# A change to a kernel

A Trainium2 kernel in raw Bass. Each change is traced through the code before it is run; then its result is given, and at the end why.

## The inputs

From the reference program:

~~~python
kernel_name = 'mk_hybrid_d2_jaxref_r8_4ea434'
~~~

The reference program's inputs, by name, type and shape:

~~~text
L0_attn_a_x: float32 [2, 1024, 128]
L0_attn_a_qkv_w: float32 [384, 128]
L0_attn_a_qkv_b: float32 [384]
L0_attn_a_out_w: float32 [128, 128]
L0_attn_a_out_b: float32 [128]
L0_attn_b_W_in: float32 [256, 128]
L0_attn_b_b_in: float32 [256]
L0_attn_b_W_s: float32 [128, 128]
L0_attn_b_b_s: float32 [128]
L0_attn_b_W_o: float32 [128, 128]
L0_attn_b_b_o: float32 [128]
L0_ffn_w_gate: int32 [384, 128]
L0_ffn_w_up: int32 [384, 128]
L0_ffn_w_down: int32 [128, 384]
L1_attn_a_W_q: float32 [128, 128]
L1_attn_a_W_k: float32 [128, 128]
L1_attn_a_W_v: float32 [128, 128]
L1_attn_a_W_o: float32 [128, 128]
L1_attn_a_W_down_kv: float32 [128, 32]
L1_attn_a_W_up_k: float32 [32, 128]
L1_attn_a_W_up_v: float32 [32, 128]
L1_attn_b_in_proj_w: float32 [560, 128]
L1_attn_b_conv_w: float32 [128, 1, 4]
L1_attn_b_conv_b: float32 [128]
L1_attn_b_out_proj_w: float32 [128, 144]
L1_attn_b_ln_g: float32 [128]
L1_attn_b_ln_b: float32 [128]
L1_attn_b_gn_g: float32 [128]
L1_attn_b_gn_b: float32 [128]
L1_attn_b_A_log: float32 [128, 16]
L1_attn_b_D: float32 [128]
L1_ffn_w1_w: float32 [512, 128]
L1_ffn_w1_s: float32 [512]
L1_ffn_w2_w: float32 [512, 128]
L1_ffn_w2_s: float32 [512]
L1_ffn_h1_w: float32 [512, 512]
L1_ffn_h1_s: float32 [512]
L1_ffn_h2_w: float32 [512, 512]
L1_ffn_h2_s: float32 [512]
L1_ffn_w3_w: float32 [128, 512]
L1_ffn_w3_s: float32 [128]
~~~

## The kernel

This version passes the check below. Parts that the changes do not touch are left out, as marked.

~~~python
from contextlib import ExitStack
import numpy as np
import concourse.bass as bass
from concourse import mybir
F32 = mybir.dt.float32
BF16 = mybir.dt.bfloat16
I32 = mybir.dt.int32
U8 = mybir.dt.uint8
ALU = mybir.AluOpType
ACT = mybir.ActivationFunctionType
AX_X = mybir.AxisListType.X
P = 128
B, S = 2, 1024
TOK = B * S
CH = 512
NCH = TOK // CH
H, HD = 16, 8
GH = 4
# ... lines 19 to 29 left out
NKT = S // P
LAMBDA = 0.01
KP = 48
# ... lines 33 to 39 left out
def shape_constants():
# ... lines 41 to 69 left out
    for half in range(2):
        neg[64 * half + KP:64 * half + KP + MROWS] = -1
# ... lines 72 to 81 left out
def build(nc, W, out):
    ctx = ExitStack()
    with ctx:
# ... lines 85 to 92 left out
        XP = sb("XP", [P, TOK])
        XR = sb("XR", [P, TOK])
# ... lines 95 to 180 left out
        def ln_pe(t, k, stage):
            src = XP if stage < 2 else XR
            for c, bank in enumerate(LN_BANKS[k]):
                if stage > 0:
                    t.wait_ge(x_ready, 2 + NCH * (stage - 1) + (c // 2 * 2 + 1 if stage == 2 else c))
                t.matmul(PS[:, bank, :], center[:], src[:, c * CH:(c + 1) * CH], start=True,
# ... lines 187 to 354 left out
        def a0_exp_act(a, n):
# ... lines 356 to 358 left out
            for half in range(2):
                a.wait_ge(a0_s, 2 * n + half + 1)
                nc.scalar.activation(E0[n % 2][:, 2 * half * m:2 * (half + 1) * m].rearrange("p (g q) -> p g q", g=2),
                                     PS[:, 2 * half:2 * half + 2, 0:m], ACT.Exp).then_inc(a0_s_free, 1)
# ... lines 363 to 407 left out
        def a0_mask_dve(v, n):
            c, w, q0, q1, m = window_of(n)
            window = windowf[:, q0:q1].rearrange("p (o q) -> p o q", o=1).broadcast_to((P, 2 * GH, q1 - q0))
            for half in range(2):
                e = queries(E0[n % 2][:, 2 * half * m:2 * (half + 1) * m], q1 - q0)
                v.wait_ge(a0_s_free, 2 * n + half + 1)
# ... lines 414 to 499 left out
        def f0_dve(v, use, natural):
# ... lines 501 to 506 left out
            def down(c, j):
                v.wait_ge(f0_y, NCH * use + c + 1)
                if natural:
                    dst = XR[:, bass.ds((c - j) * CH, S)].rearrange("p (a two) -> p a two", two=2)[:, :, j]
                    v.tensor_tensor(dst, PS[:, 4, :], XP[:, chunk(c)], ALU.add).then_inc(x_ready, 1)
# ... lines 512 to 539 left out
                    t.matmul(PS[:, c - 3, :], woT[:], HS[:, c - 3, :], start=True, stop=True).then_inc(b0_y, 1)
        def b0_act(a):
            for c in range(NCH + 1):
                if c < NCH:
                    a.wait_ge(b0_gv, c + 1)
                    nc.scalar.activation(GT[:, c, :], PS[:, 2 * c, :], ACT.Sigmoid, bias=bin_[:, 0:1]).then_inc(b0_gate, 1)
                if c >= 1:
                    a.wait_ge(b0_s, c)
                    nc.scalar.activation(SV[:, c - 1, :], PS[:, 2 * c - 1, :], ACT.Tanh, bias=bs_[:, 0:1]).then_inc(b0_sv, 1)
        def b0_dve(v):
            def scan(c):
                v.wait_ge(b0_gate, c + 1)
                v.tensor_scalar(SA[:, c, :], GT[:, c, :], -1.0, 1.0, ALU.mult, ALU.add).then_inc(b0_a, 1)
                v.wait_ge(b0_sv, c + 1)
                v.tensor_tensor(SBB[:, c, :], GT[:, c, :], SV[:, c, :], ALU.mult).then_inc(b0_b, 1)
                v.wait_ge(b0_a, c + 1)
                v.wait_ge(b0_b, c + 1)
                if c % 2 == 1:
                    v.wait_ge(b0_h, c)
                v.tensor_tensor_scan(HS[:, c, :], SA[:, c, :], SBB[:, c, :],
                                     0.0 if c % 2 == 0 else HS[:, c - 1, CH - 1:CH], ALU.mult, ALU.add).then_inc(b0_h, 1)
            def residual(c):
                x = slice(c * CH, (c + 1) * CH)
                v.wait_ge(b0_y, c + 1)
                v.scalar_tensor_tensor(out=XS[:, c, :], in0=PS[:, c, :], scalar=bo_[:, 0:1], in1=XN[:, x],
                                       op0=ALU.add, op1=ALU.add).then_inc(b0_t, 1)
                v.wait_ge(b0_t, c + 1)
                v.tensor_tensor(XR[:, x], XR[:, x], XS[:, c, :], ALU.add).then_inc(x_ready, 1)
            for c in range(NCH + 3):
                if c < NCH:
                    v.wait_ge(b0_gv, c + 1)
                    v.tensor_scalar(XV[:, c, :], PS[:, 2 * c + 1, :], bin_[:, 1:2], None, ALU.add).then_inc(b0_val, 1)
                if 1 <= c <= NCH:
                    scan(c - 1)
                if c >= 3:
                    residual(c - 3)
        arena_at[0] = 0
        ON = place([NGRP, S])
        assert arena_at[0] == PK_AT
        NSLOT = 4
        PK = place([NSLOT * 2, 2, 4, CH], BF16).rearrange("p (n e) f a t -> p n e f a t", e=2)
        VG = place([2, NKT, GH, 32])
        PT = place([2, GH, CH])
        RB = place([S])
        arena_at[0] = 0
        V32 = SQ, place([4, CH])
        pt_at = (place([4, 3, CH], BF16), PT.rearrange("p a g s -> p (a g s)").bitcast(BF16))
        SPL = pt_at[1][:, 0:4 * 3 * CH].rearrange("p (v k s) -> p v k s", v=4, k=3), pt_at[0]
        KV, LAT = place([CH]), place([CH])
        FALL, RISE = place([S]), place([S])
        STRIP = XP[:, 0:2 * S - P]
        RS = XP[:, 2 * S - P:2 * S - P + 32]
        JUNK = ffn0[:, 0:S].bitcast(BF16).rearrange("p (a b) -> p a b", a=2)
        MX = sb("MX", [P, 2, GH * NKT])
        MXD = sb("MXD", [P, GH * NKT])
        MH = sb("MH", [P, 2, 2, P], BF16)
        VT = XN[:].rearrange("p (t a g d) -> p t a g d", t=TOK // P, a=NG, g=GH)
        PIECE_ROWS = ((slice(0, 3), slice(4, 6), slice(3, 4)), (slice(2, 5), slice(1, 6, 4), slice(0, 1)))
        scr = nc.dram_tensor("scr", (2, B, P, KP // HD, 2, 2, CH), BF16).ap()
        scr_heads = scr.rearrange("s b (a g d) r f v t -> s (b a) g (d r) f (v t)", a=NG, g=GH)
        dscr = nc.dram_tensor("dscr", (NGRP, GH, S), F32).ap()
        rscr = nc.dram_tensor("rscr", (NGRP, GH, S), F32).ap()
        a1_qkv, a1_kv, a1_lat, a1_latc, a1_kr = sem("a1_qkv"), sem("a1_kv"), sem("a1_lat"), sem("a1_latc"), sem("a1_kr")
        a1_ver, a1_hi, a1_r1, a1_mid, a1_lo_free = sem("a1_ver"), sem("a1_hi"), sem("a1_r1"), sem("a1_mid"), sem("a1_lo_free")
        a1_v, a1_tab, a1_zero = sem("a1_v"), sem("a1_tab"), sem("a1_zero")
        a1_stored = sem("a1_stored_even"), sem("a1_stored_odd")
        pk_in = [[sem(f"pk_in{sl}{sub}") for sub in range(2)] for sl in range(NSLOT)]
        pk_m, p1_s, p1_free = sem("pk_m"), sem("p1_s"), sem("p1_free")
        m_c, m_t, m_h, m_l = sem("m_c"), sem("m_t"), sem("m_h"), sem("m_l")
        den_out, den_in, den_r, rec_out, rec_in, a1_nrm = (sem(f"a1_{x}") for x in (
            "den_out", "den_in", "den_r", "rec_out", "rec_in", "nrm"))
        dg_s, dg_fix, dg_m, dg_free = sem("dg_s"), sem("dg_fix"), sem("dg_m"), sem("dg_free")
        dg_even, a1_neg = sem("dg_even"), sem("a1_neg")
        s_s, s_free, pv_free, o_free, vg_in = sem("s_s"), sem("s_free"), sem("pv_free"), sem("o_free"), sem("vg_in")
        a1_bc, a1_inv, a1_y, a1_vg0 = sem("a1_bc"), sem("a1_inv"), sem("a1_y"), sem("a1_vg0")
        a1_sum, a1_rs = sem("a1_sum"), sem("a1_rs")
        SCALE = 1.0 / float(np.sqrt(P))
        NT1 = GH * NKT
        NS = 2 * NKT
        PACKS = 2
# ... lines 620 to 626 stand in the diff
        def row0(g):
            return 64 * (g % 2)
        def packed(n, g, v, cols, rows):
            hf = cols.start // CH
            cols = slice(cols.start - hf * CH, cols.stop - hf * CH)
            return PK[row0(g):row0(g) + rows, n % NSLOT, v // 2, hf, g // 2 * 2 + v % 2, cols]
        def key_tile(s):
            hf, i = divmod(s, NKT)
            return NKT // 2 * (hf if i % 2 == 0 else 1 - hf) + i // 2
        def is_diag(T):
            return T % 2 == 0
        DECAYED = (5, 0, 6, 3)
        def a1_prep_pe(t):
            wait_loads(t, 3)
            for c in range(NCH):
                x = XN[:, c * CH:(c + 1) * CH]
                t.wait_ge(ln_free, ln_count(4, c))
                if c > 0:
                    t.wait_ge(a1_r1, 4 * c - 2)
                t.matmul(PS[:, 0, :], wqkv1[:, 0:P], x, start=True, stop=True)
                t.matmul(PS[:, 1, :], wqkv1[:, P:2 * P], x, start=True, stop=False)
                t.matmul(PS[:, 1, :], wqkv1[:, 2 * P:3 * P], x, start=False, stop=True).then_inc(a1_qkv, 1)
                t.wait_ge(a1_kv, c + 1)
                if c == 0:
                    t.wait_ge(ln_log, NCH * 5)
                t.matmul(PS[:, 2, :], wlow[:, 0:P], KV, start=True, stop=True).then_inc(a1_lat, 1)
                t.wait_ge(a1_latc, c + 1)
                t.wait_ge(ln_free, ln_count(4, NCH - 1))
                t.wait_ge(a1_v, c + 1)
                if c > 0:
                    t.wait_ge(a1_r1, 4 * c)
                t.matmul(PS[:, 3, :], wlow[:, P:2 * P], LAT, start=True, stop=True)
                for w in range(CH // P):
                    mm = t.matmul(PS[:, 4, w * P:(w + 1) * P], LAT[:, w * P:(w + 1) * P], wlow[:, 2 * P:3 * P],
                                  start=True, stop=True, skip_group_check=True)
                mm.then_inc(a1_kr, 1)
        def a1_prep_act(a):
            wait_loads(a, 3)
            nc.scalar.copy(negb[:], negrow[:]).then_inc(a1_neg, 1)
            nc.scalar.copy(trib[:], tri[:]).then_inc(a1_neg, 1)
            def take_kv(c):
                a.wait_ge(a1_qkv, c + 1)
                nc.scalar.copy(KV, PS[:, 1, :]).then_inc(a1_kv, 1)
            def take_latent(c):
                a.wait_ge(a1_lat, c + 1)
                nc.scalar.copy(LAT, PS[:, 2, :]).then_inc(a1_latc, 1)
            def split(c):
                if c > 1:
                    a.wait_ge(a1_stored[c % 2], STORES)
                for v in range(4):
                    a.wait_ge(a1_ver, 4 * c + v + 1)
                    nc.scalar.copy(SPL[c % 2][:, v, 0, :], PS[:, DECAYED[v], :]).then_inc(a1_hi, 1)
                if c + 1 < NCH:
                    take_kv(c + 1)
                    take_latent(c + 1)
                for v in range(4):
                    a.wait_ge(a1_r1, 4 * c + v + 1)
                    nc.scalar.copy(SPL[c % 2][:, v, 1, :], V32[c % 2][:, v, :]).then_inc(a1_mid, 1)
            take_kv(0)
            take_latent(0)
            for c in range(NCH):
                split(c)
        def a1_prep_dve(v):
            v.wait_ge(a1_tab, 48)
            v.wait_ge(ln_free, ln_count(4, NCH - 1))
            with v.Fori(0, B) as b:
                for j in range(2):
                    c = b * 2 + j
                    v.wait_ge(a1_qkv, c + 1)
                    for n, tab in ((0, FALL), (1, RISE), (2, RISE), (3, FALL)):
                        if n == 2:
                            v.wait_ge(a1_kr, c + 1)
                        v.scalar_tensor_tensor(out=PS[:, DECAYED[n], :], in0=PS[:, 0 if n < 2 else 3, :],
                                               scalar=SCALE if n < 2 else 1.0, in1=tab[:, j * CH:(j + 1) * CH],
                                               op0=ALU.mult, op1=ALU.mult).then_inc(a1_ver, 1)
                    def rest(n):
                        v.wait_ge(a1_hi, 4 * c + n + 1)
                        v.wait_ge(a1_lo_free, 4 * c + n + 1)
                        v.tensor_tensor(V32[j][:, n, :], PS[:, DECAYED[n], :], SPL[j][:, n, 0, :], ALU.subtract).then_inc(a1_r1, 1)
                    rest(0)
# ... lines 707 to 710 left out
        def a1_minus_ones(g):
            g.wait_ge(x_ready, 1 + NCH)
            g.wait_ge(a0_qz, GH * NCH)
            for i, r in enumerate((32, 96)):
                rows = PK[r:r + KP + MROWS - 32, :, 1, :, :, :].rearrange("p n f a t -> p n (f a t)")
                nc.gpsimd.memset(rows, -1.0).then_inc(a1_zero, 1)
                g.wait_ge(a1_zero, i + 1)
        def a1_ones(g):
            nc.gpsimd.memset(VG[:, :, :, :, :].rearrange("p a k g d -> p (a k g d)"), 0.0).then_inc(a1_vg0, 1)
            g.wait_ge(a1_vg0, 1)
            for sl in range(2):
                nc.gpsimd.memset(VG[:, sl, :, :, HD:HD + 1], 1.0).then_inc(a1_vg0, 1)
            nc.gpsimd.memset(RB, 1.0).then_inc(a1_vg0, 1)
            g.wait_ge(a1_vg0, 4)
        def a1_prep_pool(g):
            with g.Fori(0, NCH // 2) as i:
                for j in range(2):
                    for v in range(4):
                        g.wait_ge(a1_mid, 4 * (i * 2 + j) + v + 1)
                        nc.gpsimd.tensor_tensor(SPL[j][:, v, 2, :], V32[j][:, v, :], SPL[j][:, v, 1, :],
                                                ALU.subtract).then_inc(a1_lo_free, 1)
        def a1_pool(g):
            a1_prep_pool(g)
            g.wait_ge(a1_v, 1 + NCH)
            g.wait_ge(a1_vg0, 4)
            def values(n):
                b, a_ = divmod(n, NG)
                if n >= 2:
                    g.wait_ge(pv_free, NS * (n - 1))
                src = VT[:, b * NKT:(b + 1) * NKT, a_, :, :]
                nc.gpsimd.tensor_copy(VG[:, n % 2, :, :, 0:HD], src).then_inc(vg_in, 1)
            def normalize(n):
                g.wait_ge(rec_in, 64 * (n + 1))
                nc.gpsimd.tensor_tensor(ON[:, n, :], ON[:, n, :], RB, ALU.mult).then_inc(a1_nrm, 1)
            values(0)
            values(1)
            for n in range(NGRP - 1):
                if n + 2 < NGRP:
                    values(n + 2)
                normalize(n)
        def max_row(g, q):
            return NTH * (q // KH) + 8 * (g % 2) + KH * (g // 2) + q % KH
        def maxima_at(j):
            return NKT * j - (LEAD - NTH) // 2
        def unit_of(u):
            m, k = divmod(u, NT1)
            hf, k = divmod(k, NTH)
            pair, k = divmod(k, 2 * KH)
            return m, 2 * pair + 1 - k % 2, KH * hf + k // 2
        P1_PAIRS = (4, 6)
        def unit_pe(t, u, half):
            m, g, q = unit_of(u)
            bank = P1_PAIRS[u % 2] + half
            if half == 0:
                if u >= 2:
                    t.wait_ge(p1_free, u - 1)
                if q == 0:
                    t.wait_ge(pk_in[m % NSLOT][g // 2], 2 * 16 * PACKS * (m // NSLOT + 1))
            edge = P * (q + 1)
            lo, hi = half * CH, (half + 1) * CH
            for v, k0, k1 in ((0, lo, min(hi, edge)), (1, max(lo, edge), hi)):
                if k0 < k1:
                    mm = t.matmul(PS[:, bank, k0 - lo:k1 - lo], packed(m, g, v, slice(q * P, (q + 1) * P), KP),
                                  packed(m, g, 2 + v, slice(k0, k1), KP), start=True, stop=True, skip_group_check=True)
            if half == 1:
                mm.then_inc(p1_s, 1)
        def unit_dve(v, u):
            m, g, q = unit_of(u)
            bank = P1_PAIRS[u % 2]
            v.wait_ge(p1_s, u + 1)
            at = S - P - q * P
            v.tensor_tensor_reduce(JUNK[:, u % 2, :], PS[:, bank:bank + 2, :].rearrange("p a b -> p (a b)"),
                                   STRIP[:, at:at + S], 1.0, -3.0e38, ALU.mult, ALU.max,
                                   MX[:, m % 2, max_row(g, q):max_row(g, q) + 1]).then_inc(p1_free, 1)
        def maxima_pe(t, j):
            t.wait_ge(m_c, j + 1)
            if j > 0:
                t.wait_ge(dg_free, (maxima_at(j) + 1) // 2)
            t.transpose(PS[0:2 * NTH, D_BANK, 0:P], MXD[:], ident[:]).then_inc(m_t, 1)
        def both_sides_dve(v, j):
            m, hf = divmod(j, 2)
            src = MX[:, m % 2, NTH * hf:NTH * (hf + 1)].rearrange("p (h v q) -> p h v q", h=GH, v=1).broadcast_to((P, GH, 2, KH))
            v.wait_ge(p1_free, NTH * (j + 1))
# ... lines 794 to 800 stand in the diff
            v.wait_ge(m_h, j + 1)
            v.tensor_tensor(MH[rows, j % 2, 1, :], PS[rows, D_BANK, 0:P], MH[rows, j % 2, 0, :],
                            ALU.subtract).then_inc(m_l, 1)
        def layout(T):
            hf, kt = T % NS // NKT, key_tile(T % NS)
            if not is_diag(T):
                return ((1 if hf * CH < kt * P else 0, 0, 0, CH),), (0, CH), None, ((0, CH, 0),)
            r = kt % 4
            return (
                (((0, P, P, CH),), (P, CH), 0, ((0, CH, 0),)),
                (((0, 0, 2 * P, CH), (1, 2 * P, 0, P)), (0, 3 * P), 3 * P, ((0, 2 * P, 2 * P), (2 * P, CH, 0))),
                (((0, P, 3 * P, CH), (1, 2 * P, 0, 2 * P)), (P, CH), 0, ((0, 2 * P, 2 * P), (2 * P, CH, 0))),
                (((1, 0, 0, 3 * P),), (0, 3 * P), 3 * P, ((0, CH, 0),)),
            )[r]
        def diag_pe(t, T, heads):
            n, kt, d = T // NS, key_tile(T % NS), T // 2
            cols = slice(kt * P, (kt + 1) * P)
            if heads[0] == HEADS[0]:
                if d > 0:
                    t.wait_ge(dg_free, d)
                t.wait_ge(m_l, sum(maxima_at(j) < T for j in range(2 * NGRP)))
            else:
                t.wait_ge(dg_even, 2 * d + 1)
            for g in heads:
                mm = t.matmul(PS[:, D_BANK, g * P:(g + 1) * P], packed(n, g, 2, cols, KP), packed(n, g, 0, cols, KP),
                              start=(g == 0), stop=False, skip_group_check=True)
            mm.then_inc(dg_even if heads[0] == HEADS[0] else dg_s, 1)
        def diag_max_pe(t, T, heads):
            n, kt, d = T // NS, key_tile(T % NS), T // 2
            cols = slice(kt * P, (kt + 1) * P)
            if heads[0] == HEADS[0]:
                t.wait_ge(dg_fix, d + 1)
            else:
                t.wait_ge(dg_even, 2 * d + 2)
            for g in heads:
                mm = t.matmul(PS[:, D_BANK, g * P:(g + 1) * P], negb[row0(g):row0(g) + KP + MROWS, :],
                              packed(n, g, 0, cols, KP + MROWS), start=False, stop=True, skip_group_check=True)
            mm.then_inc(dg_even if heads[0] == HEADS[0] else dg_m, 1)
        def score_head(T, i):
            return i if T >= RING else HEADS[i]
        def score_bank(T, i):
            return S_BANKS[i if T >= RING else i % 2]
        def scores_pe(t, T, i):
            n, s = divmod(T, NS)
            kt, hf, g, e = key_tile(s), s // NKT, score_head(T, i), GH * T + i
            if T == RING and i >= 2:
                t.wait_ge(p1_free, NUNIT)
            elif e >= 2:
                t.wait_ge(s_free, e - (3 if T > RING else 1))
            for v, at, a_, b_ in layout(T)[0]:
                mm = t.matmul(PS[:, score_bank(T, i), at:at + b_ - a_],
                              packed(n, g, 2 + v, slice(kt * P, (kt + 1) * P), KP + MROWS),
                              packed(n, g, v, slice(hf * CH + a_, hf * CH + b_), KP + MROWS),
                              start=True, stop=True, skip_group_check=True)
            mm.then_inc(s_s, 1)
        def value_halves(T):
            (a0_, b0_, q0_), *rest = layout(T)[3]
            parts = ((a0_, b0_, q0_),) + tuple(rest) if rest else ((0, CH // 2, 0), (CH // 2, CH, CH // 2))
            last = layout(T)[2]
            return parts if last is None or last >= CH // 2 else parts[::-1]
        def pv_pe(t, T, half):
            n, s = divmod(T, NS)
            hf, kt = s // NKT, key_tile(s)
            if half == 0:
                t.wait_ge(s_free, GH * (T + 1))
                if s % NKT == 0 and T > 0:
                    t.wait_ge(o_free, 2 * n + hf)
            elif is_diag(T):
                t.wait_ge(dg_free, T // 2 + 1)
            a_, b_, q = value_halves(T)[half]
            for g in range(GH):
                mm = t.matmul(PS[32 * g:32 * g + 32, O_BANK, q:q + b_ - a_], VG[:, n % 2, kt, g, :],
                              PT[:, T % 2, g, a_:b_], start=(s % NKT == 0), stop=(s % NKT == NKT - 1),
                              skip_group_check=True)
            if half == 1:
                mm.then_inc(pv_free, 1)
        def exp_act(a, T, i):
            e = GH * T + i
            a0_, a1_ = layout(T)[1]
            a.wait_ge(s_s, e + 1)
            nc.scalar.activation(PT[:, T % 2, score_head(T, i), a0_:a1_], PS[:, score_bank(T, i), a0_:a1_], ACT.Exp
                                 ).then_inc(s_free, 1)
        def diag_exp_act(a, T):
            at = layout(T)[2]
            a.wait_ge(dg_m, T // 2 + 1)
            nc.scalar.activation(PT[:, T % 2, :, at:at + P], PS[:, D_BANK, :].rearrange("p (g q) -> p g q", g=GH),
                                 ACT.Exp).then_inc(dg_free, 1)
        def half_out(a, n, hf):
            a.wait_ge(pv_free, NS * n + NKT * (hf + 1))
            nc.scalar.copy(ON[:, n, hf * CH:(hf + 1) * CH], PS[:, O_BANK, :]).then_inc(o_free, 1)
        def fix_dve(v, T):
            v.wait_ge(dg_s, T // 2 + 1)
            v.tensor_tensor(PS[:, D_BANK, :], PS[:, D_BANK, :], fixT[:], ALU.mult).then_inc(dg_fix, 1)
        A1_OUT = (6, 7, 6, 4)
        A1_SUM = {2: 7, 3: 0}
        LAST = NG - 1
        def output(c, a):
            return ON[:, c // 2 * NG + a, c % 2 * CH:(c % 2 + 1) * CH]
        def project_pe(t, c, a):
            if c // 2 * NG + a < NGRP - 1:
                t.wait_ge(a1_nrm, c // 2 * NG + a + 1)
            else:
                t.wait_ge(a1_inv, c - 1)
            mm = t.matmul(PS[:, A1_OUT[c], :], wo1[:, a * P:(a + 1) * P], output(c, a), start=(a == 0), stop=(a == LAST))
            if a == LAST:
                mm.then_inc(a1_y, 1)
        def last_sums_pe(t, c):
            if c == 2:
                t.wait_ge(ln_free, 1 + late_count(LN5[0], 1))
            t.wait_ge(o_free, 2 * NGRP + c - 3)
            t.matmul(PS[:, A1_SUM[c], :], denspread[:], output(c, LAST), start=True, stop=True).then_inc(a1_sum, 1)
        def last_inverse_act(a, c):
            if c == 2:
                a.wait_ge(p1_free, NUNIT)
            a.wait_ge(a1_sum, c - 1)
            nc.scalar.activation(SQ[:, c, :], PS[:, A1_SUM[c], :], ACT.Ln).then_inc(a1_rs, 1)
            a.wait_ge(a1_rs, c - 1)
            nc.scalar.activation(SQ[:, c, :], SQ[:, c, :], ACT.Exp, scale=-1.0).then_inc(a1_bc, 1)
        def last_norm_dve(v, c):
            v.wait_ge(a1_bc, c - 1)
            v.tensor_tensor(output(c, LAST), output(c, LAST), SQ[:, c, :], ALU.mult).then_inc(a1_inv, 1)
        def a1_residual_dve(v, c):
            v.wait_ge(a1_y, c + 1)
            x = XR[:, c * CH:(c + 1) * CH]
# ... lines 925 to 933 stand in the diff
                t.matmul(PS[:, bank, 0:2 * P], ident[:], w1T[:, 0:2 * P], start=True, stop=True)
        def a1_pe(t):
            a1_prep_pe(t)
            idle_pe(t, 18, 7)
            t.wait_ge(a1_v, 1 + NCH)
            t.wait_ge(a1_r1, 4 * NCH)
            for u in range(LEAD):
                unit_pe(t, u, 0)
                unit_pe(t, u, 1)
                idle_pe(t, 1, O_BANK)
                if u == NTH + 1:
                    maxima_pe(t, 0)
            diag_pe(t, 0, HEADS[0:2])
            diag_pe(t, 0, HEADS[2:4])
            t.wait_ge(a1_neg, 2)
            for T in range(NSTEP):
                n, s = divmod(T, NS)
                u = LEAD + 2 * T
                turn = TURNS.get(T)
                def unit(k, half):
                    if u < NUNIT:
                        unit_pe(t, u + k, half)
                def diag(heads):
                    if is_diag(T):
                        diag_max_pe(t, T, heads)
# ... lines 959 to 965 stand in the diff
                def block(heads):
                    if after_turn:
                        diag_pe(t, T, heads)
                    elif turn is None:
                        diag(heads)
                scores_pe(t, T, 0)
                unit(0, 0)
                block(HEADS[0:2])
                scores_pe(t, T, 1)
                unit(0, 1)
                if T >= RING:
                    scores_pe(t, T, 2)
                    scores_pe(t, T, 3)
                    block(HEADS[2:4])
                if T == SIXTH_FREE:
                    t.wait_ge(ln_free, 1 + late_count(LN5[0], 1))
                if T == PROJ_FROM:
                    t.wait_ge(p1_free, NUNIT)
                for c, a in PROJ_PE.get(T, ()):
                    project_pe(t, c, a)
                if T > 0:
                    pv_pe(t, T - 1, 0)
                if T < RING:
                    scores_pe(t, T, 2)
                unit(1, 0)
                if T < RING:
                    block(HEADS[2:4])
                if turn is not None:
                    maxima_pe(t, turn)
                if T < RING:
                    scores_pe(t, T, 3)
                unit(1, 1)
                if T > 0:
                    pv_pe(t, T - 1, 1)
                if after_turn:
                    diag_max_pe(t, T, HEADS[0:2])
                    diag_max_pe(t, T, HEADS[2:4])
                if T == LN5_AT:
                    t.wait_ge(x_ready, 1 + NCH * 4 + 2)
                    center_pe(t, LN5[0], 0, 6, XR)
                if T == LN5_AT + 2:
                    variance_pe(t, LN5[0], 0, 6)
                if T == LAST_SUMS:
                    last_sums_pe(t, 2)
            pv_pe(t, NSTEP - 1, 0)
            pv_pe(t, NSTEP - 1, 1)
            last_sums_pe(t, 3)
            project_pe(t, 3, 0)
            project_pe(t, 3, 1)
            project_pe(t, 3, 2)
            project_pe(t, 3, LAST)
        def a1_act(a):
            a1_prep_act(a)
            for T in range(NSTEP):
                n, s = divmod(T, NS)
                if T >= 2:
                    a.wait_ge(pv_free, T - 1)
                for i in range(GH):
                    exp_act(a, T, i)
                if is_diag(T):
                    diag_exp_act(a, T)
                if T == LN5_AT:
                    square_act(a, LN5[0], 0, 6)
                if T == LN5_AT + 2:
                    root_act(a, LN5[0], 0, 6)
                if s == NKT:
                    half_out(a, n, 0)
                if s == 0 and n > 0:
                    half_out(a, n - 1, 1)
                if T == LAST_SUMS:
                    last_inverse_act(a, 2)
            half_out(a, NGRP - 1, 1)
            last_inverse_act(a, 3)
        def a1_dve(v):
            a1_prep_dve(v)
            for u in range(LEAD):
                unit_dve(v, u)
                if u == NTH - 1:
                    both_sides_dve(v, 0)
                if u == NTH + 1:
                    maxima_dve(v, 0)
            fix_dve(v, 0)
            for T in range(NSTEP):
                n, s = divmod(T, NS)
                u = LEAD + 2 * T
                if T in TURNS:
                    both_sides_dve(v, TURNS[T])
                if T - 1 in TURNS:
                    fix_dve(v, T)
                if u < NUNIT:
                    unit_dve(v, u)
                if T in TURNS:
                    maxima_dve(v, TURNS[T])
                elif not is_diag(T) and T + 1 < NSTEP:
                    fix_dve(v, T + 1)
                if u < NUNIT:
                    unit_dve(v, u + 1)
                if s == RECIPROCAL_AT and n > 0:
                    v.wait_ge(den_in, 16 * n)
                    v.reciprocal(RS, RS).then_inc(den_r, 1)
                for c, a in PROJ_PE.get(T, ()):
                    if a == LAST and c < 2:
                        a1_residual_dve(v, c)
                if T == LN5_AT + 1:
                    centered_dve(v, LN5[0], 0, 6, XN)
                if T == LN5_AT + 4:
                    scale_dve(v, LN5[0], 0, XN)
                if T == LAST_SUMS + 2:
                    last_norm_dve(v, 2)
            a1_residual_dve(v, 2)
            last_norm_dve(v, 3)
            a1_residual_dve(v, 3)
        def a1_sp(sp):
            sp.wait_ge(x_ready, 1 + NCH * 4)
            for dst, name in ((STRIP, "strip"), (FALL, "fall"), (RISE, "rise")):
                sp.dma_start(dst, W[name]).then_inc(a1_tab, 16)
            def stores(c):
                b, j = c // 2, c % 2
                for k in range(3):
                    for v in range(4):
                        rows = PIECE_ROWS[v // 2][k]
                        if k == 0:
                            sp.wait_ge(a1_hi, 4 * c + v + 1)
                        elif k == 1:
                            sp.wait_ge(a1_mid, 4 * c + v + 1)
                        else:
                            sp.wait_ge(a1_lo_free, 8 + 4 * c + v + 1)
                        dst = scr[v // 2, b, :, rows, j, v % 2, :]
                        sp.dma_start(dst, SPL[c % 2][:, v, k:k + 1, :].broadcast_to((P, 3 - k, CH))
                                     ).then_inc(a1_stored[c % 2], 16)
            def packs(n):
                for g in (1, 0, 3, 2):
                    for side in range(2):
                        dst = PK[row0(g):row0(g) + KP, n % NSLOT, side, :, g // 2 * 2:g // 2 * 2 + 2, :].rearrange("p f v t -> p f (v t)")
                        sp.dma_start(dst, scr_heads[side, n, g]).then_inc(pk_in[n % NSLOT][g // 2], 16)
# ... lines 1101 to 1111 stand in the diff
                    sp.dma_start(dscr[n, g:g + 1, :], ON[32 * g + HD:32 * g + HD + 1, n, :]).then_inc(den_out, 16)
                sp.wait_ge(den_out, 64 * (n + 1))
                if n > 0:
                    sp.wait_ge(rec_out, 16 * n)
                sp.dma_start(RS, dscr[n].rearrange("g (t q) -> (g t) q", q=32)).then_inc(den_in, 16)
            def reciprocals(n):
                sp.wait_ge(den_r, n + 1)
                sp.dma_start(rscr[n].rearrange("g (t q) -> (g t) q", q=32), RS).then_inc(rec_out, 16)
                sp.wait_ge(rec_out, 16 * (n + 1))
                if n > 0:
                    sp.wait_ge(a1_nrm, n)
                for g in range(GH):
                    sp.dma_start(RB[32 * g:32 * g + HD, :], rscr[n, g:g + 1, :].broadcast_to((HD, S))).then_inc(rec_in, 16)
            stores(0)
            stores(1)
            sp.wait_ge(a1_stored[0], STORES)
            sp.wait_ge(a1_stored[1], STORES)
            sp.wait_ge(a1_zero, 2)
# ... lines 1130 to 1139 stand in the diff
            maxima(2)
            for n in range(NGRP - 1):
                denominators(n)
                maxima(2 * n + 3)
                if n + NSLOT < NGRP:
                    sp.wait_ge(pv_free, NS * (n + 1))
                    packs(n + NSLOT)
                reciprocals(n)
                if n + 2 < NGRP:
                    maxima(2 * n + 4)
        f1_gu, f1_silu, f1_h_free = sem("f1_gu"), sem("f1_silu"), sem("f1_h_free")
        f1_p, f1_g, f1_y, x_f1, x_m = sem("f1_p"), sem("f1_g"), sem("f1_y"), sem("x_f1"), sem("x_m")
        S_W1, S_W2, S_H1, S_H2, S_W3 = 0, NJ1, 2 * NJ1, 3 * NJ1, 4 * NJ1
        arena_at[0] = 0
        F1_SG, F1_H = place([2, CH]), [place([NJ1, CH]) for _ in range(3)]
        HH = place([DS, CH])
        DBX, HC = place([2, CH]), place([8, CH])
        BCP = place([TOK], BF16)
        XC = place([KW - 1 + S])
        XA, DT, DU, SG = (place([TOK]) for _ in range(4))
        BR, YA = place([CH]), ffn0[:, 0:2 * CH].rearrange("p (a b) -> p a b", a=2)
        HL, AN = place([DS]), place([DS])
        STT_, MV, GS = place([B, 2 * 6]), place([B, 2]), place([B, 8])
        HN, SZ = XP, SQ[:].rearrange("p c s -> p (c s)")
        V_CW, V_CB, V_GG, V_GB, V_D, V_A = 2, 2 + KW, 3 + KW, 4 + KW, 5 + KW, 6 + KW
        m_norm = mvec[:, 0:1], mvec[:, 1:2]
        m_p, m_x, m_z, m_abs, m_sg, m_gate = (sem(f"m_{x}") for x in ("p", "x", "z", "abs", "sg", "gate"))
        m_conv, m_silu, m_exp, m_ln, m_dt = (sem(f"m_{x}") for x in ("conv", "silu", "exp", "ln", "dt"))
        m_du, m_bc, m_an, m_done, m_pad = (sem(f"m_{x}") for x in ("du", "bc", "an", "done", "pad"))
        m_bb, m_cb, m_da, m_dbx, m_st, m_hc = (sem(f"m_{x}") for x in ("bb", "cb", "da", "dbx", "st", "hc"))
        m_pair, m_hp, m_quad, m_hl, m_sy, m_y = (sem(f"m_{x}") for x in ("pair", "hp", "quad", "hl", "sy", "y"))
        m_gn, m_gt, m_gd, m_yn, m_out, m_tmp, m_xn = (sem(f"m_{x}") for x in ("gn", "gt", "gd", "yn", "out", "tmp", "xn"))
        B_BANK, C_BANK, ST_BANK = 4, 5, 7
        NU = DS * NCH
        F1_TICKS = 2 * (NJ1 + 4 * NJ1 + 2) // 2
        ALL_TICKS = 2 * NCH * F1_TICKS
        F1_RING, F1_USES = 3, 17
        f1_gate, m_z_silu = sem("f1_gate"), sem("m_z_silu")
        LN5 = {0: 0, 1: 1}
        LN6, LN7, LN8 = (0, 2, 4, 6), (1, 3, 5, 8), (7, 9, 10, 11)
        def late_count(pos, j):
            return NCH * 5 + 2 * pos + j + 1
        def chunk_count(n):
            return NCH * 5 + 4 + n + 1
        def chunk_root(n):
            return NCH * 5 + 2 + n + 1
        def center_pe(t, pos, b, bank, src):
            for j in range(2):
                t.matmul(PS[:, bank + j, :], center[:], src[:, chunk(2 * b + j)], start=True,
                         stop=True).then_inc(ln_centered, 1)
        def variance_pe(t, pos, b, bank):
            for j in range(2):
                t.wait_ge(ln_squared, late_count(pos, j))
                t.wait_ge(ln_copied, 2 * pos + j + 1)
                t.matmul(PS[:, bank + j, :], mean[:], SQ[:, 2 * b + j, :], start=True, stop=True).then_inc(ln_var, 1)
        def square_act(a, pos, b, bank):
            for j in range(2):
                a.wait_ge(ln_centered, late_count(pos, j))
                nc.scalar.activation(SQ[:, 2 * b + j, :], PS[:, bank + j, :], ACT.Square).then_inc(ln_squared, 1)
        def centered_dve(v, pos, b, bank, dst):
            for j in range(2):
                v.wait_ge(ln_squared, late_count(pos, j))
                v.tensor_copy(dst[:, chunk(2 * b + j)], PS[:, bank + j, :]).then_inc(ln_copied, 1)
        def root_act(a, pos, b, bank):
            root = SQ[:, 2 * b:2 * b + 2, :]
            nc.scalar.preload_act_table_set(LOG_EXP)
            a.wait_ge(ln_var, late_count(pos, 1))
            nc.scalar.activation(root, PS[:, bank:bank + 2, :], ACT.Ln, bias=eps[:, 2:3]).then_inc(ln_log, 1)
            a.wait_ge(ln_log, NCH * 5 + pos + 1)
            nc.scalar.activation(root, root, ACT.Exp, scale=-0.5).then_inc(ln_root, 1)
        def scale_dve(v, pos, b, dst):
            v.wait_ge(ln_copied, 2 * pos + 2)
            v.wait_ge(ln_root, NCH * 5 + pos + 1)
            for j in range(2):
                d, root = dst[:, chunk(2 * b + j)], SQ[:, 2 * b + j, :]
                v.tensor_tensor(d, d, root, ALU.mult).then_inc(ln_free, 1)
        def chunk_center_pe(t, c, bank, src):
            t.matmul(PS[:, bank, :], center[:], src[:, chunk(c)], start=True, stop=True).then_inc(ln_centered, 1)
        def chunk_var_pe(t, n, c, bank):
            t.wait_ge(ln_squared, chunk_count(n))
# ... lines 1220 to 1229 left out
        def chunk_scale_dve(v, n, c, bank, dst):
            v.wait_ge(ln_root, chunk_root(n))
            v.tensor_tensor(dst[:, chunk(c)], PS[:, bank, :], SQ[:, c, :], ALU.mult).then_inc(ln_free, 1)
# ... lines 1233 to 1252 left out
        def f1_pe(t, g0, g1):
            for g in range(g0, g1):
# ... lines 1255 to 1268 left out
                elif k < 20:
                    q, half = divmod(k - 4, 2)
                    layer, blk = divmod(q, NJ1)
                    if half == 0:
                        ring_free(t, i, 8 + q)
                    for kk in (2 * half, 2 * half + 1):
# ... lines 1275 to 1281 left out
                    if half == 1:
                        mm.then_inc(f1_p, 1)
                else:
                    half = k - 20
                    if half == 0:
                        ring_free(t, i, 16)
                    for kk in (2 * half, 2 * half + 1):
# ... lines 1289 to 1291 left out
                    if half == 1:
# ... lines 1293 to 1919 left out
        def _(sp):
            sp.dma_start(XP[:], W["xT"]).then_inc(x_in, 16)
            for done, n0, n1 in load_parts:
                for t, name in loads[n0:n1]:
                    sp.dma_start(t if name in early_at else t[:], W[name]).then_inc(done, 16)
            a1_sp(sp)
            for c in range(NCH):
                sp.wait_ge(x_f1, NCH + c + 1)
                sp.dma_start(out[:, chunk(c)], XR[:, chunk(c)]).then_inc(out_done, 16)
            sp.wait_ge(out_done, 16 * NCH)
# ... lines 1930 to 2060 left out
~~~

## The check

Each version is built for the chip and then run in the instruction-level simulator with its race detector on. The run must end, and the outputs must be finite and agree with the reference within bounds. A version can fail by a data race, a semaphore race, a deadlock, NaN or inf, wrong values, a read of memory that it has not written, or a refusal by the build. The simulator fills memory that was never written with NaN and refuses most reads of bytes that still belong to an earlier tile.

## Change 1, to the kernel above

~~~diff
--- before.py
+++ after.py
@@ -620,7 +620,7 @@
         STORES = 16 * 4 * 3
         NSTEP, NUNIT = NGRP * NS, NGRP * NT1
         NTH, KH = NT1 // 2, NKT // 2
-        LEAD = NTH + 10
+        LEAD = NTH + 6
         S_BANKS, D_BANK, O_BANK = (0, 1, 4, 5), 2, 3
         RING = (NUNIT - LEAD) // 2 + 1
         HEADS = (0, 2, 1, 3)
@@ -794,7 +794,7 @@
             v.tensor_copy(MXD[:].rearrange("p (h v q) -> p h v q", h=GH, v=2), src).then_inc(m_c, 1)
         def maxima_dve(v, j):
             if j >= 2:
-                v.wait_ge(pk_m, 64 * (j - 1))
+                v.wait_ge(pk_m, 32 * (j - 1))
             v.wait_ge(m_t, j + 1)
             rows = slice(0, 2 * NTH)
             v.tensor_copy(MH[rows, j % 2, 0, :], PS[rows, D_BANK, 0:P]).then_inc(m_h, 1)
@@ -925,9 +925,9 @@
             v.tensor_tensor(x, PS[:, A1_OUT[c], :], x, ALU.add).then_inc(x_ready, 1)
         TURNS = {maxima_at(j): j for j in range(1, 2 * NGRP)}
         PROJ_FROM = (NUNIT - LEAD) // 2 + 1
-        PROJ_PE = {PROJ_FROM: ((0, 0), (0, 1)), PROJ_FROM + 1: ((0, 2), (0, 3)), PROJ_FROM + 2: ((1, 0), (1, 1)),
-                   PROJ_FROM + 3: ((1, 2), (1, 3)), NSTEP - 4: ((2, 0), (2, 1)), NSTEP - 3: ((2, 2),), NSTEP - 1: ((2, 3),)}
-        LAST_SUMS, LN5_AT, SIXTH_FREE = NSTEP - 4, NSTEP - 9, NSTEP - 4
+        PROJ_PE = {PROJ_FROM: ((0, 0), (0, 1), (0, 2)), PROJ_FROM + 1: ((0, 3), (1, 0), (1, 1)), PROJ_FROM + 2: ((1, 2), (1, 3)),
+                   NSTEP - 3: ((2, 0), (2, 1)), NSTEP - 2: ((2, 2),), NSTEP - 1: ((2, 3),)}
+        LAST_SUMS, LN5_AT, SIXTH_FREE = NSTEP - 4, NSTEP - 8, NSTEP - 3
         RECIPROCAL_AT = 6
         def idle_pe(t, times, bank):
             for _ in range(times):
@@ -959,7 +959,7 @@
                     elif T + 1 < NSTEP:
                         diag_pe(t, T + 1, heads)
                 if s % NKT == 0:
-                    t.wait_ge(pk_m, 64 * (T // NKT + 1))
+                    t.wait_ge(pk_m, 32 * (T // NKT + 1))
                 if s == 0:
                     t.wait_ge(vg_in, n + 1)
                 after_turn = T - 1 in TURNS
@@ -1101,11 +1101,10 @@
             def maxima(j):
                 sp.wait_ge(m_l, j + 1)
                 n, hf = divmod(j, 2)
-                for half in range(2):
-                    for k in range(2):
-                        row = 64 * half + KP + k
-                        dst = PK[row:row + 1, n % NSLOT, 0, hf, :, :].rearrange("p a (t q) -> p (a t) q", q=P)
-                        sp.dma_start(dst, MH[NTH * half:NTH * half + NTH, j % 2, k, :]).then_inc(pk_m, 16)
+                for k in range(2):
+                    dst = PK[KP + k:KP + k + 65:64, n % NSLOT, 0, hf, :, :].rearrange("p a (t q) -> p (a t) q", q=P)
+                    src = MH[0:2 * NTH, j % 2, k, :]
+                    sp.dma_start(dst, src).then_inc(pk_m, 16)
             def denominators(n):
                 sp.wait_ge(o_free, 2 * n + 2)
                 for g in range(GH):
@@ -1130,10 +1129,10 @@
             packs(0)
             stores(2)
             stores(3)
+            sp.wait_ge(a1_stored[0], 2 * STORES)
+            maxima(0)
             packs(1)
-            sp.wait_ge(a1_stored[0], 2 * STORES)
             sp.wait_ge(a1_stored[1], 2 * STORES)
-            maxima(0)
             packs(2)
             maxima(1)
             packs(3)
~~~

### Trace

1. Hunks in order.
   - `LEAD` goes from NTH+10 to NTH+6. This moves `maxima_at`, `TURNS`, `RING` and `PROJ_FROM`.
   - `maxima_dve` waits `pk_m` at 32*(j-1) instead of 64*(j-1).
   - `PROJ_PE`, `LN5_AT` and `SIXTH_FREE` are rescheduled (banks 6, 7).
   - The PE wait on `pk_m` becomes 32*(T//NKT+1).
   - `maxima(j)` sends two DMAs from MH to PK rows instead of four.
   - SP startup: the wait on `a1_stored[0]` and `maxima(0)` move ahead of `packs(1)`. The wait on `a1_stored[1]` stays before `packs(2)`.

2. Constants. XN's view gives NG=4, hence NGRP=8, NKT=8, NS=16, NSTEP=128, NT1=32, NTH=16, KH=4, NUNIT=256. LEAD goes 26→22, RING and PROJ_FROM 116→118. `maxima_at(j)` = 8j-3 (was 8j-5), so the turns are T=5, 13, ..., 117. All are odd, so a turn never falls on a diagonal step, as `is_diag(T)` needs.

3. Does each turn find its units finished? At T=8j-3, u = 22+16j-6 = 16(j+1). `both_sides_dve` waits `p1_free` >= 16(j+1), which covers units 0..16j+15, all earlier on DVE. For j=15, T=117 and u=256, with `p1_free` 256 already due. For j=0, `maxima_pe` sits at u=17 < 22, inside the lead loop on both engines. These match.

4. D_BANK around a turn. `maxima_pe` waits `dg_free` >= (8j-2)//2 = 4j-1, which is the diagonals of T=0..8j-4. The last was started at 8j-5 (not a turn) and exponentiated in ACT step 8j-4. The next diagonal, T=8j-2, is the `after_turn` step: `diag_pe` waits `m_l` for all maxima_at < T, j+1 of them, so DVE's reads of bank 2 are over. At T=8j-1, `diag_pe(8j)` waits `dg_free` 4j, supplied by ACT step 8j-2 from `diag_max_pe` at the end of that PE step. There is no cycle. For T=0, maxima_at(0)=-3 < 0 asks `m_l` >= 1.

5. Ring change. The last units are 254 and 255 at T=116. At T=118, `scores_pe` with i>=2 waits `p1_free` NUNIT before banks 4 and 5, and the projection waits the same before bank 6. T=118 is also `after_turn`, and `block(HEADS[2:4])` runs in the `T >= RING` branch, so the diagonal is whole.

6. `pk_m` counts. Each `maxima` now adds 2*16=32. PE at T=8j wants 32(j+1): maxima 0..j. DVE at j wants 32(j-1): maxima 0..j-2, the previous users of MH[j%2]. Can a later DMA meet an earlier wait? `maxima(j)` needs `m_l` j+1, which needs PE's transpose at 8j-3, which lies after PE passed `pk_m` >= 32j at T=8(j-1). So only one pair is in flight at a time, and each wait takes the whole pair.

7. The new DMA. The destination slice KP+k:KP+k+65:64 is 48, 112 for k=0 and 49, 113 for k=1, below 128. Its shape is [2,16,128] and the source is MH[0:32, ...] of [32,128], both BF16, 4096 elements. MX row is 16*hf + 8*(g%2)+4*(g//2)+q%4, and `both_sides_dve` doubles it to 16*(g%2)+8*(g//2)+4v+q%4. Destination half g%2, index (a t) = 4*(2*(g//2)+v)+t: flat order agrees.

8. Legality of that DMA. The Trainium skill's DMA page warns against a non-leading SBUF dim stepping whole partitions. Here both sides step partitions in dim 0 only (64 in the destination, 1 in the source), and the engine share is k=2, dividing 2 and 32 evenly. The ranks differ, but the replaced DMA paired [1,16,128] with [16,128], so exact shape equality is not demanded. Whether a 32-against-2x16 split is accepted is not printed; this stays as residual risk.

9. Does the stride hit bytes others read? `diag_pe` and units read rows 0..47 and 64..111 of the slot; the DMA writes only 48, 49, 112, 113. Score and maximum matmuls read KP+MROWS rows after the PE wait on `pk_m`. The other half `hf` is separate columns. Disjoint or ordered.

10. SP startup. SPL[0] aliases PT, and its stores(2) must end before `exp_act` of T=0 writes PT. T=0 scores wait `pk_m` 32 from `maxima(0)`, issued after `a1_stored[0]` reaches 2*STORES. Closed. SPL[1] aliases ON, first written by `half_out(0,0)` at ACT T=8. That waits `pv_free` 8, from PE after its T=8 wait on `maxima(1)`, which SP issues after `a1_stored[1]` 2*STORES. Closed. `packs(1)` to `packs(3)` read only batch 0 of scr, complete after the earlier STORES waits; `packs(4)` comes later than both.

11. Could SP block on `maxima(0)`? It needs units 0..15 and the transpose at u=17, all group 0, covered by `packs(0)`. Group 1 begins at unit 32, T=5; `packs(1)` and `packs(2)` precede `maxima(1)`, whose `m_l` comes at T=5. Later, `denominators(n)` wakes at T=16n+16, `maxima(2n+3)` at 16n+21, the reciprocal at 16n+22, `maxima(2n+4)` at 16n+29: still SP's order. No hang.

12. Projections. T=118: (0,0..2); 119: (0,3),(1,0),(1,1); 120: (1,2),(1,3). DVE does residual 0 at 119 and residual 1 at 120. LN5_AT=120: `center_pe` at the end of PE's step waits both `x_ready` counts, so banks 6 and 7 are drained. This now meets s==8: ACT does `square_act` before `half_out(7,0)`, whose `pv_free` 120 comes from pv(119,1), earlier on PE; PE needs `o_free` 15 only at T=121. No cycle.

13. Tail. Variance and root at 122, scale at DVE 124. `last_sums_pe(2)` at the end of PE 124 waits that `ln_free` before bank 7, and DVE needs nothing later from PE. SIXTH_FREE at 125 precedes (2,0),(2,1) in bank 6. (2,2) at 126 needs `a1_nrm` 7, and (2,3) at 127 needs `a1_inv` 1 from DVE 126. The order of `a1_y` is unchanged.

14. Weighing. No race, hang or wrong count follows from the printed lines. The riskiest access is the 64-stride DMA, closed by the matching row order and by dim 0 carrying the partitions; its unequal ranks leave some doubt with the build. The forecast is a pass.

Verdict before the run: it passes the check (chance of passing: 77 in 100).

### Result

The version passed the check. It also gave the right result on a Trainium2 chip.

## Why change 1 passed

A near version deadlocked:

~~~text
DeadlockException: Deadlock detected!
simulate(): machine quiescent with 21 timeline(s) still parked — deadlock:
  core 0 I-10385: parked on SemWait { wait: SyncWait { sync_type: semaphore, id: 111, ant_name: Some("ln_squared"), wait_mode: sem_ge_imm, wait_value: Some(21), wait_reg: None }, receive_overhead_ns: 7 }
  core 0 I-11514: parked on SemWait { wait: SyncWait { sync_type: semaphore, id: 117, ant_name: Some("ln_free"), wait_mode: sem_ge_imm, wait_value: Some(26), wait_reg: None }, receive_overhead_ns: 35 }
[cut]
~~~

From that version to this one:

~~~diff
--- before.py
+++ after.py
@@ -926,7 +926,7 @@
         TURNS = {maxima_at(j): j for j in range(1, 2 * NGRP)}
         PROJ_FROM = (NUNIT - LEAD) // 2 + 1
-        PROJ_PE = {PROJ_FROM: ((0, 0), (0, 1)), PROJ_FROM + 1: ((0, 2), (0, 3)), PROJ_FROM + 2: ((1, 0), (1, 1)),
-                   PROJ_FROM + 3: ((1, 2), (1, 3)), NSTEP - 4: ((2, 0), (2, 1)), NSTEP - 3: ((2, 2),), NSTEP - 1: ((2, 3),)}
-        LAST_SUMS, LN5_AT, SIXTH_FREE = NSTEP - 4, NSTEP - 9, NSTEP - 4
+        PROJ_PE = {PROJ_FROM: ((0, 0), (0, 1), (0, 2)), PROJ_FROM + 1: ((0, 3), (1, 0), (1, 1)), PROJ_FROM + 2: ((1, 2), (1, 3)),
+                   NSTEP - 3: ((2, 0), (2, 1)), NSTEP - 2: ((2, 2),), NSTEP - 1: ((2, 3),)}
+        LAST_SUMS, LN5_AT, SIXTH_FREE = NSTEP - 4, NSTEP - 8, NSTEP - 3
         RECIPROCAL_AT = 6
         def idle_pe(t, times, bank):
~~~

The tightest place is the layer norm inside the last steps. At T == `LN5_AT`, PE runs `t.wait_ge(x_ready, 1 + NCH * 4 + 2)`, which is 19. The nineteenth increment is `a1_residual_dve(v, 1)`, and that waits for `a1_y` 2 from `project_pe` (1, 3). PE must therefore issue (1, 3) no later than step `LN5_AT`, and DVE must reach residual 1 before `centered_dve` at `LN5_AT + 1`.

`LEAD` is 22, so `PROJ_FROM` is 118. The passing lines put (1, 3) at `PROJ_FROM + 2` = 120 and `LN5_AT = NSTEP - 8` = 120. PE projects earlier in that step, DVE does residual 1 at 120 and centres at 121.

The near version keeps (1, 3) at `PROJ_FROM + 3` = 121 with `LN5_AT` = 119. PE stops at 119 for an increment that needs its own step 121. DVE stops at 120 on `ln_squared`, before residual 1. The message's `ln_squared` 21 equals `late_count(0, 0)`, likely that `centered_dve`. The `ln_free` 26 waiter is likely downstream; its line is not identified. The rule, from the code: an in-order engine cannot wait for work that depends on its own later instruction. With `LEAD` 26, `PROJ_FROM` was 116, so (1, 3) fell on 119 and protected the old numbers.

The trace in hindsight. The forecast was right. Step 12 decided it: (1, 3) and residual 1 both fall at 120, where PE waits for the two `x_ready` counts. It did not spell out that `centered_dve` follows at 121, the other half of the order.

The recount agrees: turns at 8j-3, `pk_m` 32 per call, rows 48 and 112 or 49 and 113, `pv_free` 120, `o_free` 15.

The pass settles the doubt of step 8: the build accepts [2,16,128] against [32,128]. Step 2's `NGRP` and step 10's aliasing through `place` rest partly on left-out lines.

To carry over. When a lead count shifts a software pipeline, recompute every step derived from it and every fixed step counted from the end. Check that each PE wait on a residual comes after the projection feeding it, and that DVE reaches that residual before its own wait for work that PE issues behind that PE wait.
